# A change to a kernel

A Trainium2 kernel in raw Bass. Each change is traced through the code before it is run; then its result is given, and at the end why.

## The inputs

From the reference program:

~~~python
kernel_name = 'mk_vit_tower_d1_tok_img512_r4_0ab9c4'
~~~

The reference program's inputs, by name, type and shape:

~~~text
x: float32 [128, 3, 224, 224]
L0_tok_W: float32 [128, 2352]
L0_tok_b: float32 [128]
L0_tok_class_token: float32 [1, 128]
L0_tok_pos_embed: float32 [65, 128]
L0_attn_W_c: float32 [256, 128]
L0_ffn_ln_in_g: float32 [128]
L0_ffn_ln_in_b: float32 [128]
L0_ffn_router_w: float32 [128, 16]
L0_ffn_router_b: float32 [16]
L0_ffn_ew1: float32 [16, 128, 512]
L0_ffn_eb1: float32 [16, 512]
L0_ffn_ew2: float32 [16, 512, 128]
L0_ffn_eb2: float32 [16, 128]
L0_ffn_sw1: float32 [128, 256]
L0_ffn_sb1: float32 [256]
L0_ffn_sw2: float32 [256, 128]
L0_ffn_sb2: float32 [128]
L0_ffn_ff_ln_g: float32 [128]
L0_ffn_ff_ln_b: float32 [128]
L0_ffn_ff_w1: float32 [128, 512]
L0_ffn_ff_b1: float32 [512]
L0_ffn_ff_w2: float32 [512, 128]
L0_ffn_ff_b2: float32 [128]
~~~

## The kernel

This version passes the check below. Parts that the changes do not touch are left out, as marked.

~~~python
from contextlib import ExitStack
import numpy as np
import concourse.bass as bass
from concourse import mybir
F32 = mybir.dt.float32
F32R = mybir.dt.float32r
BF16 = mybir.dt.bfloat16
U32 = mybir.dt.uint32
I32 = mybir.dt.int32
ALU = mybir.AluOpType
ACT = mybir.ActivationFunctionType
AX = mybir.AxisListType
P = 128
D = 128
BATCH, CH, IMG, PATCH = 128, 3, 224, 28
NP = IMG // PATCH
SEQ = NP * NP
KROWS = CH * PATCH
# ... lines 19 to 21 left out
GTOK = GT * P
GIMG = GTOK // SEQ
GROUPS = PATCH_TILES // GT
TOKENS = TILES * P
E, DH, DS = 16, 512, 256
EC, SC = DH // P, DS // P
TOPK = 2
TEMP = 0.7
SHARED = 0.25
EPS = 1e-5
EROWS = 256
EH = EROWS // P
CAP = -(-TOKENS // EROWS) * EROWS + EROWS
# ... lines 35 to 44 stand in the diff
V_EB1, V_EB2 = 0, E * EC
V_SB1 = V_EB2 + E
V_SB2 = V_SB1 + SC
V_FB1 = V_SB2 + 1
V_FB2 = V_FB1 + EC
V_LG, V_LB, V_FG, V_FB, V_TB = V_FB2 + 1, V_FB2 + 2, V_FB2 + 3, V_FB2 + 4, V_FB2 + 5
V_END = V_TB + 1
def constants():
    c = np.zeros((P, C_END), np.float32)
    c[:, C_ID:C_ID + P] = np.eye(P)
    row = np.arange(P) % SEQ
    c[:, C_MASK:C_MASK + SEQ] = np.arange(SEQ)[None] < row[:, None]
# ... lines 57 to 64 left out
def build(nc, consts, x, tok_w, tok_b, cls_tok, pos, w_c, ln_g, ln_b, r_w, r_b, ew1, eb1, ew2, eb2,
          sw1, sb1, sw2, sb2, f_g, f_b, fw1, fb1, fw2, fb2, out):
    with ExitStack() as ctx:
        def sb(name, shape, dt=F32):
            return ctx.enter_context(nc.sbuf_tensor(name, shape, dt))
        def sem(name):
            return ctx.enter_context(nc.semaphore(name))
        def dram(name, shape, dt=F32):
            return nc.dram_tensor(name, shape, dt, kind="Internal").ap()
        z_rows = dram("z_rows", [ZROWS, D])
        y_rows = dram("y_rows", [EXPERT_TILES * EROWS, D])
        r_dram = dram("r_dram", [P, TILES, D])
        ht_dram = dram("ht_dram", [P, TILES, P])
        cst = sb("cst", [P, C_END])
        ident = cst[:, C_ID:C_ID + P]
        mask = cst[:, C_MASK:C_MASK + SEQ]
        iota = cst[:, C_IOTA:C_IOTA + E]
        pref = sb("pref", [P, P], BF16)
        ones = sb("ones", [P, P], BF16)
        neghalf = sb("neghalf", [P, 2 * GT])
        spare = sb("spare", [P, 1])
# ... lines 86 to 92 stand in the diff
        hcls = sb("hcls", [P, D])
        vcls = sb("vcls", [P, D])
        pos_all = sb("pos_all", [P, TILES * TOPK])
        w_all = sb("w_all", [P, TILES * TOPK])
        base = sb("base", [P, E])
        XCOLS = GIMG * NP * IMG
        XZ = XCOLS // 4
# ... lines 100 to 106 stand in the diff
            assert carved[0] <= 2 * XCOLS
            return region[:, carved[0] - n:carved[0]]
        W = EC * P
        w1b = [carve(W) for _ in range(4)]
        w2b = [carve(W).rearrange("p (c d) -> p c d", c=EC) for _ in range(4)]
        zin = [carve(EH * D).rearrange("p (h d) -> p h d", h=EH) for _ in range(4)]
        h2T = [carve(EROWS) for _ in range(2)]
        ehT = [carve(EC * EROWS).rearrange("p (c r) -> p c r", c=EC) for _ in range(2)]
        eyT = [carve(EROWS) for _ in range(2)]
        yout = [carve(EH * D).rearrange("p (h d) -> p h d", h=EH) for _ in range(2)]
        sw1_t = carve(DS)
        sw2_t = carve(SC * D).rearrange("p (c d) -> p c d", c=SC)
        fw1_t = carve(DH)
        fw2_t = carve(EC * D).rearrange("p (c d) -> p c d", c=EC)
        gat = [carve(GT * TOPK * D).rearrange("p (t k d) -> p t k d", t=GT, k=TOPK) for _ in range(2)]
        shs = carve(SC * GTOK).rearrange("p (c r) -> p c r", c=SC)
        shF = carve(GTOK)
        moe = carve(GT * D).rearrange("p (t d) -> p t d", t=GT)
        z4 = carve(GT * D).rearrange("p (t d) -> p t d", t=GT)
# ... lines 126 to 129 left out
        r_res = carve(TILES * D)
# ... lines 131 to 133 left out
        xf = sb("xf", [P, SLOTS * 2 * GTOK])
        xpair = [xf[:, u * 2 * GTOK:(u + 1) * 2 * GTOK].rearrange("p (t j) -> p t j", j=2) for u in range(SLOTS)]
# ... lines 136 to 139 left out
        def tm(name):
            return sb(name, [P, GT, D])
# ... lines 142 to 147 left out
        xs = sb("xs", [P, GIMG, SEQ])
# ... lines 149 to 197 left out
        zeros = sb("zeros", [P, EH * D])
        zsrc = zeros[:, :].rearrange("p (h d) -> p h d", h=EH)
        bank = [ctx.enter_context(nc.psum_tensor(f"bank{i}", [P, 512], F32)) for i in range(8)]
        def tiles_of(b, w=D):
            return bank[b][:, 0:GT * w].rearrange("p (t d) -> p t d", t=GT)
        pa = bank[0]
        t1, t2, s_ps, t3 = tiles_of(2), bank[3], tiles_of(1), bank[5]
        c_ps, w_ps, t4, t5 = bank[2], bank[3], tiles_of(4), bank[5]
        l_ps = bank[6][:, 0:GT * E].rearrange("p (t e) -> p t e", t=GT)
        p_ps = bank[7][:, 0:(GT + 1) * E].rearrange("p (t e) -> p t e", t=GT + 1)
        w_laid, pads_zeroed = sem("w_laid"), sem("pads_zeroed")
        ld_id, ld_const, ld_w = sem("ld_id"), sem("ld_const"), sem("ld_w")
        memset_done, dve_setup = sem("memset_done"), sem("dve_setup")
# ... lines 211 to 217 stand in the diff
        var1_ready, rstd1_ready, xh_ready, vp_ready = sem("var1_ready"), sem("rstd1_ready"), sem("xh_ready"), sem("vp_ready")
        t2_done, xT_ready, s_done, smax_ready = sem("t2_done"), sem("xT_ready"), sem("s_done"), sem("smax_ready")
        e_ready, a_ready, t3_done, aT_ready = sem("e_ready"), sem("a_ready"), sem("t3_done"), sem("aT_ready")
        c_done, cT_ready, w_done, th_ready = sem("c_done"), sem("cT_ready"), sem("w_done"), sem("th_ready")
        t4_done, var2_ready, rstd2_ready, z_ready = sem("t4_done"), sem("var2_ready"), sem("rstd2_ready"), sem("z_ready")
        r_ready, t5_done, hT_ready, l_done = sem("r_ready"), sem("t5_done"), sem("hT_ready"), sem("l_done")
        rs_ready = sem("rs_ready")
        gate_ready, gexp_ready, m2_ready, p_done, pos_ready = (
            sem("gate_ready"), sem("gexp_ready"), sem("m2_ready"), sem("p_done"), sem("pos_ready"))
        dve_step = sem("dve_step")
        r_free, hT_free = sem("r_free"), sem("hT_free")
        z_free = [sem(f"z_free{u}") for u in range(2)]
# ... lines 230 to 255 left out
        DVE_STEPS, DVE_STEPS3 = A_STEPS + R_STEPS, 3
        def bc(ap, shape):
            return ap.to_broadcast(shape)
        def groups(eng, first, last, body):
            assert (last - first) % 2 == 0
            with eng.Fori(0, (last - first) // 2) as i:
                for j in range(first, first + 2):
                    body(i * 2 + j, j % 2, i + j // 2)
        def one(body, g):
            body(g, g % 2, g // 2)
        def plain(eng):
            eng.sem_inc(wait_carried, 1)
# ... lines 268 to 274 stand in the diff
            if i >= SLOTS:
                eng.wait_ge(xpair_used, g * PAIRS + (i + 1 - SLOTS))
            elif not (isinstance(g, int) and g == 0):
                eng.wait_ge(xpair_used, (g - 1) * PAIRS + (max(range(i, PAIRS, SLOTS)) + 1))
        def zero_tails(eng, first):
            eng.wait_ge(tail_ready, 1)
            with eng.Fori(0, E // 8) as e:
                rows = [eng.value_load(tail[0:1, bass.ds(e * 4 + (first + n), 1)], min_val=0, max_val=ZROWS - EROWS)
                        for n in range(4)]
                for row in rows:
                    eng.dma_start(z_rows[bass.ds(row, EROWS)].rearrange("(h p) d -> p h d", p=P), zsrc)\
                       .then_inc(tails_zeroed, 16)
        block = ctx.enter_context(nc.Block())
        @block.sync
        def _(sp):
            def load_x(g, k):
                for b in range(GIMG):
                    dst = xb[k][0:KROWS].rearrange("p (b n w) -> p b n w", b=GIMG, n=NP)[:, b]
                    for c in range(CH):
                        src = x[bass.ds(g * GIMG + b, 1), c].rearrange("o (n y) w -> y (o n) w", y=PATCH)
                        sp.dma_start(dst[c:KROWS:CH], src).then_inc(x_loaded[k], 16)
            def reload_x(g, k):
                sp.wait_ge(xpair_used, (g - 1) * PAIRS)
                load_x(g, k)
            def stores(r, k, h, nt=GT):
                tile = r * GT - GT if nt == GT else PATCH_TILES
                sp.wait_ge(hT_ready, r + 1)
                sp.dma_start(ht_dram[:, bass.ds(tile, nt)],
                             hT[:, 0:nt * P].rearrange("p (t c) -> p t c", t=nt)).then_inc(hT_free, 16)
                sp.wait_ge(r_ready, r + 1)
# ... lines 305 to 314 stand in the diff
            def step(g, k, h):
                reload_x(g + 2, k)
                stores(g, k, h)
            reload_x(2, 0)
            stores(0, 0, 0, 1)
            groups(sp, 1, GROUPS - 3, step)
            one(step, GROUPS - 3)
            one(stores, GROUPS - 2)
            one(stores, GROUPS - 1)
            one(stores, GROUPS)
            zero_tails(sp, 0)
            def expert_weights(j, n):
# ... lines 327 to 342 left out
            sp.wait_ge(xpair_used, GROUPS * PAIRS)
            sp.wait_ge(tab_ready, 1)
            expert_weights(0, 0)
            rows = [first_row(j) for j in range(4)]
# ... lines 347 to 350 left out
            expert_rows(0, 0, rows[0])
            for j in range(1, 4):
                expert_rows(j, j, rows[j])
# ... lines 354 to 356 left out
            for dst, src in ((sw1_t, sw1), (sw2_t, sw2.rearrange("(c p) d -> p c d", p=P)), (fw1_t, fw1),
                             (fw2_t, fw2.rearrange("(c p) d -> p c d", p=P))):
                sp.dma_start(dst, src).then_inc(w3_loaded, 16)
# ... lines 360 to 366 left out
            sp.dma_start(r_res[:, PATCH_TILES * D:], r_dram[:, PATCH_TILES]).then_inc(r_loaded, 16)
# ... lines 368 to 374 left out
            def store_out(q, nt=GT):
                sp.wait_ge(out_ready, q + 2)
                res = r_res.rearrange("p (t d) -> p t d", d=D)
                for t in range(nt):
                    if nt == GT:
                        dst = out[bass.ds(q * GIMG + 2 * t, 2), 1:SEQ + 1]
                    else:
                        dst = out[:, 0]
                    sp.dma_start(dst, res[:, bass.ds(q * GT + t, 1)].rearrange("p o d -> p (o d)"))\
# ... lines 384 to 398 left out
        def _(act):
            loads = [(vecs[V_EB1:V_EB2], eb1.rearrange("e (c p) -> (e c) p", p=P)),
                     (vecs[V_EB2:V_SB1], eb2), (vecs[V_SB1:V_SB2], sb1.rearrange("(c p) -> c p", p=P)),
                     (vecs[V_SB2:V_FB1], sb2.unsqueeze(0)), (vecs[V_FB1:V_FB2], fb1.rearrange("(c p) -> c p", p=P)),
                     (vecs[V_FB2:V_LG], fb2.unsqueeze(0)), (vecs[V_LG:V_LB], ln_g.unsqueeze(0)),
                     (vecs[V_LB:V_FG], ln_b.unsqueeze(0)), (vecs[V_FG:V_FB], f_g.unsqueeze(0)),
                     (vecs[V_FB:V_TB], f_b.unsqueeze(0)), (vecs[V_TB:V_END], tok_b.unsqueeze(0)),
                     (pos_t[0:SEQ], pos[1:SEQ + 1]), (pos_t[SEQ:P], pos[1:SEQ + 1]),
                     (hcls[:, :], cls_tok[0].partition_broadcast(P)), (pos0, pos[0].partition_broadcast(P)),
                     (wc[:, :, :], w_c.rearrange("(k f) o -> f k o", k=2)), (rw[:, :], r_w),
                     (rb[:, :], r_b.partition_broadcast(P))]
            assert len(loads) == N_LOADS
# ... lines 411 to 421 stand in the diff
            act.wait_ge(setup_t, 2)
            act.activation(xclsT, bank[7][:, P:2 * P], ACT.Copy).then_inc(xclsT_ready, 1)
# ... lines 424 to 435 stand in the diff
            def take_x(g):
                act.wait_ge(t2_done, g + 1)
                act.activation(xT, t2[:, :], ACT.Copy)
                act.activation(xs[:, :, 0:SEQ - 1], t2[:, :].rearrange("p (i s) -> p i s", s=SEQ)[:, :, 0:SEQ - 1],
                               ACT.Copy).then_inc(xT_ready, 1)
            def take_z(g, k, h, nt=GT):
                if not (isinstance(g, int) and g == 0):
                    act.wait_ge(hT_free, g * 16)
                act.wait_ge(t5_done, g + 1)
                act.activation(hT[:, 0:nt * P], t5[:, 0:nt * P], ACT.Identity, scale=col(V_LG), bias=col(V_LB))\
                   .then_inc(hT_ready, 1)
            def take_r(g, k, h, nt=GT):
                if not (isinstance(g, int) and g == 0):
# ... lines 449 to 459 left out
            def take_a(g):
                act.wait_ge(t3_done, g + 1)
                act.activation(aT[:, :], t3[:, :], ACT.Copy).then_inc(aT_ready, 1)
            def take_c(g):
                act.wait_ge(c_done, g + 1)
                act.activation(cT[:, :], c_ps[:, :], ACT.Copy).then_inc(cT_ready, 1)
            def take_w(g, nt=GT):
                act.wait_ge(w_done, g + 1)
                act.activation(th[:, 0:nt * P], w_ps[:, 0:nt * P], ACT.Tanh, scale=0.5).then_inc(th_ready, 1)
            def body(g, k, h, ahead=2, nt=GT):
                def high(lo, hi):
                    if ahead:
                        copy_act(g + 1, 1 - k, h + k, lo, hi)
# ... lines 473 to 491 stand in the diff
                high_next(2, 3)
                take_w(g + 1)
                high_next(3, 4)
            take_w(0, 1)
            copy_act(0, 0, 0, 0, PAIRS)
            copy_act(1, 1, 0, 0, 1)
            take_patch(0)
            copy_act(1, 1, 0, 1, 4)
            body(0, 0, 0, nt=1)
            groups(act, 1, GROUPS - 3, body)
            one(body, GROUPS - 3)
            body(GROUPS - 2, 0, GROUPS // 2 - 1, ahead=1)
            body(GROUPS - 1, 1, GROUPS // 2 - 1, ahead=0)
# ... lines 505 to 508 left out
            def take_in(j, n):
                act.wait_ge(h2l_ready, j - 1) if n > 1 else None
                act.wait_ge(tin_done, j + 1)
                act.activation(h2T[n % 2], bank[0][:, 0:EROWS], ACT.Identity, scale=col(V_LG), bias=col(V_LB))\
                   .then_inc(h2T_ready, 1)
            def silus(j, n, ahead=True):
                ex = act.value_load(ejc[0:1, bass.ds(j, 1)], min_val=0, max_val=E - 1)
                bias = [cols[:, bass.ds(ex * EC + c, 1)] for c in range(EC)]
                for c in range(EC):
                    if c == 2 and ahead:
                        take_in(j + 1, n + 1)
                    act.wait_ge(up_done, j * EC + c + 1)
                    act.activation(ehT[n % 2][:, c], bank[1 + c][:, 0:EROWS], ACT.Silu, bias=bias[c])\
# ... lines 522 to 532 left out
            for j in range(EXPERT_TILES - 4, EXPERT_TILES):
                silus(j, j, ahead=j + 1 < EXPERT_TILES)
            def silu3(n, b, dst, bias, w):
                act.wait_ge(u_done, n + 1)
                act.activation(dst[:, 0:w], bank[b][:, 0:w], ACT.Silu, bias=bias).then_inc(u_used, 1)
# ... lines 538 to 540 left out
            def sh_out(q, nt=GT):
                act.wait_ge(shd_done, q + 1)
                act.activation(shF[:, 0:nt * P], bank[3][:, 0:nt * P], ACT.Identity, scale=SHARED, bias=sb2q[:, 0:1])\
                   .then_inc(shF_ready, 1)
            def z_in(q, nt=GT):
                act.wait_ge(tz_done, q + 1)
                act.activation(h4T[:, 0:nt * P], bank[5][:, 0:nt * P], ACT.Identity, scale=col(V_FG), bias=col(V_FB))
                act.activation(h4h[:, 0:nt * P], bank[5][:, 0:nt * P], ACT.Identity, scale=col(V_FG), bias=col(V_FB))\
# ... lines 549 to 552 left out
            def ff_out(q, nt=GT):
                act.wait_ge(ffd_done, q + 1)
                act.activation(oF[:, 0:nt * P], bank[4][:, 0:nt * P], ACT.Identity, bias=col(V_FB2)).then_inc(oF_ready, 1)
            def ht_high(q, k, h, nt=GT):
                act.wait_ge(ht_loaded[k], h * 16 + 16)
                act.activation(hth[:, 0:nt * P], ht3[k][:, 0:nt * P], ACT.Copy).then_inc(hth_ready, 1)
# ... lines 559 to 585 left out
        def _(pool):
            pool.memset(neghalf[:, :], -0.5).then_inc(memset_done, 1)
            def rstd(var_ready, n, dst, var, ready):
                pool.wait_ge(var_ready, n)
                pool.tensor_tensor(dst, var, neghalf[:, 0:var.shape[1]], ALU.pow).then_inc(ready, 1)
            pool.wait_ge(memset_done, 2)
            for u in range(2):
                at = E * CAP + u * EROWS
                pool.dma_start(z_rows[at:at + EROWS].rearrange("(h p) d -> p h d", p=P), zsrc).then_inc(z_free[u], 16)
# ... lines 595 to 618 left out
            pool.tensor_tensor(past, past, bc(dsh[:, :].unsqueeze(1), [P, TILES * TOPK, E]), ALU.mult)\
# ... lines 620 to 632 left out
            def gather(q, k, s, nt=GT):
                if s == 0:
                    pool.wait_ge(idx_ready, q + 1)
                if not (isinstance(q, int) and q < 2):
# ... lines 637 to 655 left out
            gather(2, 0, 0)
            step3(0, 0, 0)
            groups(pool, 1, GROUPS - 3, step3)
            step3(GROUPS - 3, 1, GROUPS // 2 - 2, a=1)
            step3(GROUPS - 2, 0, GROUPS // 2 - 1, b=1, a=0)
            step3(GROUPS - 1, 1, GROUPS // 2 - 1, b=0, a=0)
        @block.vector
        def _(dve):
            dve.memset(ones[:, :], 1.0)
            dve.memset(a_bd[:, :, :], 0.0)
            dve.memset(zeros[:, :], 0.0)
            dve.memset(one_e[:, :], 1.0)
# ... lines 668 to 679 stand in the diff
            def link(ins):
                n[0] += 1
                ins.then_inc(dve_setup, 1)
            def settle():
                dve.wait_ge(dve_setup, n[0])
            link(dve.tensor_copy(pref[:, :], cst[:, C_PREF:C_PREF + P]))
            link(dve.tensor_copy(base[:, :], cst[:, C_BASE:C_BASE + E]))
            link(dve.tensor_tensor(hcls[:, :], hcls[:, :], pos0, ALU.mult))
            settle()
            link(dve.bn_stats(st[:, 0], hcls[:, :]))
            settle()
            link(dve.bn_aggr(mv[:, 0], st[:, 0]))
# ... lines 692 to 701 left out
            def stats(src, nt, st, mv, link, settle):
                for t in range(nt):
                    ins = dve.bn_stats(st[:, t], src(t))
                settle(link(ins))
                plain(dve)
                for t in range(nt):
                    ins = dve.bn_aggr(mv[:, t], st[:, t])
                settle(link(ins))
            def normalise(dst, src, mv, scale, nt):
                for t in range(nt):
                    ins = dve.tensor_scalar(dst[:, t], src[:, t], mv[:, t, 0:1], scale[:, t:t + 1],
                                            ALU.subtract, ALU.mult)
                return ins
            mask3 = bc(mask.unsqueeze(1), [P, GT, SEQ])
            def attend_norm(g, k, link, settle):
# ... lines 717 to 729 stand in the diff
                slot = r * nk - nk if nt == GT else PATCH_TILES * TOPK
                def link(ins):
                    m[0] += 1
                    ins.then_inc(dve_step, 1)
# ... lines 734 to 753 stand in the diff
                src = h[1 - k][:, 0:nt] if nt == GT else hcls[:, :].unsqueeze(1)
                settle(link(dve.scalar_tensor_tensor(out=h2[:, 0:nt], in0=t4[:, 0:nt], scalar=0.5, in1=src,
                                                     op0=ALU.mult, op1=ALU.add)))
                stats(lambda t: h2[:, t], nt, st2, mv2, link, settle)
                dve.tensor_scalar(var2[:, 0:nt], mv2[:, 0:nt, 1], EPS, None, ALU.add)
                dve.tensor_scalar(var2[:, GT:GT + nt], mv2[:, 0:nt, 1], 1.0 + EPS, EPS * EPS, ALU.mult, ALU.add)\
                   .then_inc(var2_ready, 1)
                if attn:
                    dve.wait_ge(s_done, r + 1)
                    for i in range(2):
                        q = slice(i * SEQ, (i + 1) * SEQ)
                        ins = dve.tensor_tensor(s_t[q], s_ps[q, :, q], mask3[q], ALU.mult)
                    settle(link(ins))
# ... lines 767 to 773 stand in the diff
                                             in1=bc(vcls[:, :].unsqueeze(1), [P, GT, D]), op0=ALU.mult,
                                             op1=ALU.add).then_inc(vp_ready, 1)
                    dve.wait_ge(e_ready, r + 1)
                    settle(link(dve.tensor_reduce(sm[:, :], s_t[:, :, :], AX.X, ALU.add)))
                    link(dve.tensor_tensor(s_t[:, :, :], s_t[:, :, :], mask3, ALU.mult))
                    settle(link(dve.reciprocal(rsm[:, :], sm[:, :])))
                    for i in range(2):
# ... lines 781 to 794 stand in the diff
                for t in range(nt):
                    ins = dve.max(m8[:, t], lg[:, t])
                settle(link(ins))
                plain(dve)
                for t in range(nt):
                    ins = dve.max_index(i8[:, t], m8[:, t], lg[:, t])
                i8_step = link(ins)
                top = m8[:, 0:nt, 0:1]
                dve.tensor_tensor(d18[:, 0:nt, 0:E], lg[:, 0:nt], bc(top, [P, nt, E]), ALU.subtract)
                dve.tensor_tensor(d18[:, 0:nt, E:E + TOPK], m8[:, 0:nt, 0:TOPK], bc(top, [P, nt, TOPK]),
                                  ALU.subtract).then_inc(gate_ready, 1)
                settle(i8_step)
                settle(link(dve.tensor_copy(i2[:, 0:nk].rearrange("p (t k) -> p t k", k=TOPK), i8[:, 0:nt, 0:TOPK])))
                settle(link(dve.tensor_tensor(oh[:, 0:nk], bc(iota.unsqueeze(1), [P, nk, E]),
# ... lines 809 to 815 stand in the diff
                base4 = bc(base[:, :].unsqueeze(1), [P, nt, E])
                for s in range(TOPK):
                    ins = dve.tensor_tensor(pp[:, 0:nt, s], p_ps[:, 0:nt], base4, ALU.add)
                pp_step = link(ins)
                settle(gsm_step)
                gsm_step = link(dve.reciprocal(rgsm[:, 0:nt], gsm[:, 0:nt]))
                settle(pp_step)
# ... lines 823 to 829 stand in the diff
                settle(pp_step)
# ... lines 831 to 842 stand in the diff
            body(GROUPS - 2, 0, GROUPS // 2 - 1, ahead=1)
            body(GROUPS - 1, 1, GROUPS // 2 - 1, ahead=0)
            body(GROUPS, 0, GROUPS // 2, attn=False, ahead=0)
            dve.wait_ge(dve_step, GROUPS * DVE_STEPS + R_STEPS)
            dve.tensor_copy(tail[:, :], base[0:1, :]).then_inc(tail_ready, 1)
            n[0] = 0
            def tlink(ins):
                n[0] += 1
                ins.then_inc(tab_step, 1)
                dve.wait_ge(tab_step, n[0])
            ebase = cst[:, C_BASE:C_BASE + E]
            tlink(dve.tensor_tensor(cnt[:, :], base[:, :], ebase, ALU.subtract))
# ... lines 855 to 868 left out
            tlink(dve.tensor_scalar(ejc[:, :], bank[6][0:1, 0:EXPERT_TILES], float(E - 1), None, ALU.min))
            dve.tensor_copy(rowj[:, :], bank[6][0:1, P:P + EXPERT_TILES]).then_inc(tab_ready, 1)
            grid = [P, TILES * TOPK, E]
            dve.tensor_tensor(past, bc(pos_all[:, :].unsqueeze(2), grid), bc(ebase.unsqueeze(1), grid), ALU.is_ge)\
               .then_inc(past_ready, 1)
            dve.wait_ge(tab_ready, 1)
            def down_bias(j, n):
# ... lines 876 to 878 left out
                dve.tensor_scalar(eyT[n % 2], bank[5 + n % 2][:, 0:EROWS], bias, None, ALU.add).then_inc(eyT_ready, 1)
            def rows_out(j, n, h_):
                if n > 1:
                    dve.wait_ge(y_free[n % 2], h_ * 16)
                dve.wait_ge(tout_done, j + 1)
                dve.tensor_copy(yout[n % 2], bank[7][:, 0:EROWS].rearrange("p (h d) -> p h d", h=EH)).then_inc(yout_ready, 1)
# ... lines 885 to 896 left out
            def step2(j, n, q=0):
                static = isinstance(j, int)
# ... lines 899 to 915 left out
            for w, high, low in ((fw1_t, fw1h, fw1l), (sw1_t, sw1h, sw1l)):
                tlink(dve.tensor_copy(high, w))
                dve.tensor_tensor(low, w, high, ALU.subtract).then_inc(fw_parts, 1)
# ... lines 919 to 932 left out
            def mix0(q, k, h_, nt=GT):
                dve.wait_ge(gathered[0][k], h_ * (16 * GT) + 16 * nt)
                dve.wait_ge(tsh_done, q + 1)
                if not (isinstance(q, int) and q == 0):
                    dve.wait_ge(z4_ready, q)
                add_rows(q, k, 0, nt, mix0_done)
            def step_of(q, at):
                dve.wait_ge(dve_step3, q * DVE_STEPS3 + at)
            def mix1(q, k, h_, nt=GT):
                dve.wait_ge(gathered[1][k], h_ * (16 * GT) + 16 * nt)
# ... lines 943 to 949 left out
            def norm(q, nt=GT):
# ... lines 951 to 957 left out
                res = r_res[:, bass.ds(q * GTOK, nt * D)].rearrange("p (t d) -> p t d", t=nt)
# ... lines 959 to 962 left out
            def z_out(q, nt=GT):
                dve.wait_ge(rstd4_ready, q + 1)
                if not (isinstance(q, int) and q == 0):
# ... lines 966 to 968 left out
            def out3(q, nt=GT):
                dve.wait_ge(tout3_done, q + 1)
                res = r_res[:, bass.ds(q * GTOK, nt * D)].rearrange("p (t d) -> p t d", t=nt)
# ... lines 972 to 975 left out
            def step3(q, k, h_, out=GT, m1=GT, m2=GT, m3=GT, sh3=GT):
# ... lines 977 to 986 left out
                if m2:
                    mix0(q + 2, k, h_ + 1, m2)
                    mix1(q + 2, k, h_ + 1, m2)
# ... lines 990 to 1007 left out
            mix0(1, 1, 0)
            mix1(1, 1, 0)
            mix_stats(1)
            step3(0, 0, 0, out=0)
            groups(dve, 1, GROUPS - 3, step3)
            step3(GROUPS - 3, 1, GROUPS // 2 - 2, m3=1, sh3=1)
            step3(GROUPS - 2, 0, GROUPS // 2 - 1, m2=1, m3=0, sh3=0)
            step3(GROUPS - 1, 1, GROUPS // 2 - 1, m1=1, m2=0, m3=0, sh3=0)
            step3(GROUPS, 0, GROUPS // 2, m1=0, m2=0, m3=0, sh3=0)
            out3(GROUPS, 1)
        @block.tensor
# ... lines 1019 to 1040 stand in the diff
                    ins = pe.transpose(dst(t), src(t), ident)
                ins.then_inc(done, 1)
            def scores(g):
                pe.wait_ge(xT_ready, g + 1)
                for t in range(GT):
                    ins = pe.matmul(s_ps[:, t], xT[:, t * P:(t + 1) * P],
                                    xs[:, 2 * t:2 * t + 2].rearrange("p i s -> p (i s)"), start=True, stop=True)
                ins.then_inc(s_done, 1)
            def context(g):
                pe.wait_ge(vp_ready, g + 1)
                pe.wait_ge(aT_ready, g + 1)
                for t in range(GT):
# ... lines 1053 to 1077 left out
            def body(g, k, h, ahead=True, nt=GT):
                def patches(lo, hi):
                    if ahead:
                        patch(g + 1, lo, hi)
                pe.wait_ge(hF_ready, g + 1)
                transposes(lambda t: t1[:, t], lambda t: hF[:, t * P:(t + 1) * P], GT, t1_done)
                patches(0, 1)
                t_th(g, nt)
                patches(1, 3)
                pe.wait_ge(xh_ready, g + 1)
                transposes(lambda t: t2[:, t * P:(t + 1) * P], lambda t: xh[:, t], GT, t2_done)
                patches(3, 4)
                scores(g)
                patches(4, 7)
                pe.wait_ge(a_ready, g + 1)
                transposes(lambda t: t3[:, t * P:(t + 1) * P], lambda t: a_bd[:, t], GT, t3_done)
                patches(7, 8)
                context(g)
# ... lines 1096 to 1104 stand in the diff
            pe.wait_ge(ld_const, 16 * N_LOADS)
            pe.transpose(bank[7][:, 0:V_END], vecs, ident[0:V_END, 0:V_END]).then_inc(setup_t, 1)
            pe.wait_ge(cols_ready, 1)
# ... lines 1108 to 1114 stand in the diff
            patch(0, 0, PAIRS)
            body(0, 0, 0, nt=1)
            groups(pe, 1, GROUPS - 1, body)
            body(GROUPS - 1, 1, GROUPS // 2 - 1, ahead=False)
            t_th(GROUPS)
            t_zz(GROUPS, 0)
            gates(GROUPS, 0)
            ranks(GROUPS)
            pe.wait_ge(ejt_ready, 1)
            for c in range(2):
                ins = pe.transpose(bank[6][0:1, c * P:(c + 1) * P], ejt[:, c:c + 1], ident)
            ins.then_inc(tej_done, 1)
            def t_in(j, n, h):
# ... lines 1128 to 1130 left out
                for i in range(EH):
                    ins = pe.transpose(bank[0][:, i * P:(i + 1) * P], zin[n % 4][:, i], ident)
                ins.then_inc(tin_done, 1)
            def t_out(j, n):
# ... lines 1135 to 1137 left out
                for i in range(EH):
                    ins = pe.transpose(bank[7][:, i * P:(i + 1) * P], eyT[n % 2][:, i * P:(i + 1) * P], ident)
                ins.then_inc(tout_done, 1)
            def up(j, n, h):
# ... lines 1142 to 1144 left out
                for c in range(EC):
                    if n > 0:
                        pe.wait_ge(eh_ready, j * EC + (c + 1 - EC))
                    for i, (w, v) in enumerate(terms):
                        ins = pe.matmul(bank[1 + c][:, 0:EROWS], w[n % 2][:, c * P:(c + 1) * P], v[n % 2],
                                        start=i == 0, stop=i == len(terms) - 1)
                    ins.then_inc(up_done, 1)
            def down(j, n, h):
                pe.wait_ge(w2_loaded[n % 4], h * 16 + 16)
                for c in range(EC):
                    pe.wait_ge(eh_ready, j * EC + c + 1)
                    ins = pe.matmul(bank[5 + n % 2][:, 0:EROWS], w2b[n % 4][:, c], ehT[n % 2][:, c],
                                    start=c == 0, stop=c == EC - 1)
                ins.then_inc(down_done, 1)
            def step2(j, n, h, first=0):
                if not (isinstance(j, int) and j + 1 >= EXPERT_TILES):
                    t_in(j + 1, n + 1, h + (n % 4 + 1) // 4)
                if not (isinstance(j, int) and j >= EXPERT_TILES):
                    up(j, n, h)
                if n - 2 >= first:
                    t_out(j - 2, n - 2)
                if n - 1 >= first and not (isinstance(j, int) and j > EXPERT_TILES):
# ... lines 1167 to 1175 left out
            def in_parts(dst, c, terms, nt):
                for i, (w, v) in enumerate(terms):
                    ins = pe.matmul(dst, w[:, c * P:(c + 1) * P], v[:, 0:nt * P], start=i == 0, stop=i == len(terms) - 1)
                ins.then_inc(u_done, 1)
            def sh_up(q, n, nt=GT):
                pe.wait_ge(htl_ready, q + 1)
                for c in range(SC):
                    if not (isinstance(n, int) and n + c < 3):
                        pe.wait_ge(u_used, n + c - 2)
                    in_parts(bank[(4 + c) % 3][:, 0:nt * P], c, ((sw1h, hth), (sw1h, htl), (sw1l, hth)), nt)
            def sh_down(q, n, nt=GT):
                pe.wait_ge(u_used, n)
                for c in range(SC):
                    ins = pe.matmul(bank[3][:, 0:nt * P], sw2_t[:, c], shs[:, c, 0:nt * P], start=c == 0, stop=c == SC - 1)
                ins.then_inc(shd_done, 1)
            def t_sh(q, nt=GT):
                pe.wait_ge(shF_ready, q + 1)
                transposes(lambda t: bank[6][:, t * P:(t + 1) * P], lambda t: shF[:, t * P:(t + 1) * P], nt, tsh_done)
            def t_z(q, nt=GT):
                pe.wait_ge(z4_ready, q + 1)
                transposes(lambda t: bank[5][:, t * P:(t + 1) * P], lambda t: z4[:, t], nt, tz_done)
            def ff_up(q, n, nt=GT):
                pe.wait_ge(h4l_ready, q + 1)
                for c in range(EC):
                    if c > 1:
                        pe.wait_ge(u_used, n + (c - 3))
                    in_parts(bank[FF_BANK[c]][:, 0:nt * P], c, ((fw1h, h4h), (fw1h, h4l), (fw1l, h4h)), nt)
            def ff_down(q, n, nt, sh2, z1):
                for c in range(EC):
                    pe.wait_ge(u_used, n + c + 1)
                    ins = pe.matmul(bank[4][:, 0:nt * P], fw2_t[:, c], ffs[:, c, 0:nt * P], start=c == 0, stop=c == EC - 1)
# ... lines 1207 to 1212 left out
            def t_out3(q, nt=GT):
                pe.wait_ge(oF_ready, q + 1)
                pe.wait_ge(out_ready, q + 1)
                transposes(lambda t: bank[7][:, t * P:(t + 1) * P], lambda t: oF[:, t * P:(t + 1) * P], nt, tout3_done)
# ... lines 1217 to 1248 left out
def kernel(**inputs):
# ... lines 1250 to 1257 left out
    for name, a in arrays.items():
        args.append(nc.dram_tensor(name, a.shape, _mybir.dt.from_np(a.dtype), kind="ExternalInput").ap())
    out = nc.dram_tensor("out_0", (BATCH, SEQ + 1, D), _mybir.dt.float32, kind="ExternalOutput").ap()
# ... lines 1261 to 1263 left out
~~~

## The check

Each version is built for the chip and then run in the instruction-level simulator with its race detector on. The run must end, and the outputs must be finite and agree with the reference within bounds. A version can fail by a data race, a semaphore race, a deadlock, NaN or inf, wrong values, a read of memory that it has not written, or a refusal by the build. The simulator fills memory that was never written with NaN and refuses most reads of bytes that still belong to an earlier tile.

## Change 1, to the kernel above

~~~diff
--- before.py
+++ after.py
@@ -35,10 +35,14 @@
 EXPERT_TILES = (TOKENS * TOPK + E * (EROWS - 1)) // EROWS
 SPARE_TILES = EXPERT_TILES - TOKENS * TOPK // EROWS
 ZROWS = E * CAP + SPARE_TILES * EROWS
-PAIRS = PATCH // 2
+MAIN = 21
+BLOCKS = ((0, 32), (32, 64), (64, KROWS))
+EXTRA = PATCH - MAIN
+W_TILES = -(-MAIN // 4)
+FOURTH = 96
+assert MAIN == len(BLOCKS) * EXTRA
+PAIRS = -(-MAIN // 2)
 SLOTS = 5
-BY_DVE = (2,5,8,11,)
-BY_ACT = tuple(i for i in range(PAIRS) if i not in BY_DVE)
 N_LOADS = 18
 C_ID, C_MASK, C_CLS, C_KEEP, C_IOTA, C_PREF, C_BASE, C_TILE = 0, 128, 192, 193, 194, 210, 338, 354
 C_END = C_TILE + 1
@@ -86,7 +90,7 @@
         cols = sb("cols", [P, V_END])
         sb2q = sb("sb2q", [P, 1])
         pos_t = sb("pos_t", [P, D])
-        wp = sb("wp", [P, PATCH, D])
+        wp = sb("wp", [P, MAIN, D])
         wc = sb("wc", [P, 2, D])
         rw = sb("rw", [P, E])
         rb = sb("rb", [P, E])
@@ -100,7 +104,8 @@
         region = sb("region", [P, 2 * XCOLS])
         xb = [region[:, u * XCOLS:(u + 1) * XCOLS] for u in range(2)]
         wnat = region[:, XCOLS:XCOLS + CH * PATCH * PATCH].rearrange("h (c y x) -> h c y x", c=CH, y=PATCH)
-        wlaid = region[:, XCOLS + CH * PATCH * PATCH:XCOLS + 2 * CH * PATCH * PATCH].rearrange("h (y c x) -> h y c x", c=CH, x=PATCH)
+        wlaid = region[:, XCOLS + CH * PATCH * PATCH:XCOLS + CH * PATCH * PATCH + P * MAIN]\
+            .rearrange("h (r s) -> h r s", s=MAIN)
         carved = [0]
         def carve(n):
             carved[0] += n
@@ -211,7 +216,8 @@
         cls_var, cls_rstd, xcls_ready = sem("cls_var"), sem("cls_rstd"), sem("xcls_ready")
         setup_t, wp_t = sem("setup_t"), sem("wp_t")
         cols_ready, xclsT_ready = sem("cols_ready"), sem("xclsT_ready")
-        xact_ready, xdve_ready, xpair_used = sem("xact_ready"), sem("xdve_ready"), sem("xpair_used")
+        xact_ready, block_moved, xpair_used = sem("xact_ready"), sem("block_moved"), sem("xpair_used")
+        gap_zeroed = sem("gap_zeroed")
         wp_ready = sem("wp_ready")
         x_loaded = [sem(f"x_loaded{u}") for u in range(2)]
         hF_ready, t1_done, h_ready = sem("hF_ready"), sem("t1_done"), sem("h_ready")
@@ -268,7 +274,11 @@
         def col(n):
             return cols[:, n:n + 1]
         def pixels(k, i):
-            return xb[k][0:KROWS].rearrange("p (t x) -> p t x", x=PATCH)[:, :, 2 * i:2 * i + 2]
+            return xb[k].rearrange("p (t x) -> p t x", x=PATCH)[:, :, 2 * i:2 * i + 2]
+        def block_parts(k, n):
+            lo, hi = BLOCKS[n]
+            buf = xb[k].rearrange("p (t x) -> p t x", x=PATCH)
+            return buf[FOURTH:FOURTH + hi - lo, :, n * EXTRA:(n + 1) * EXTRA], buf[lo:hi, :, MAIN:PATCH]
         def pair_of(i):
             return xpair[i % SLOTS]
         def wait_slot(eng, g, i):
@@ -305,10 +315,17 @@
                 sp.dma_start(r_dram[:, bass.ds(tile, nt)], rr[:, 0:nt]).then_inc(r_free, 16)
             sp.dma_start(cst[:, :], consts).then_inc(ld_id, 16)
             sp.dma_start(wnat, tok_w.rearrange("h (c y x) -> h c y x", c=CH, y=PATCH)).then_inc(ld_w, 16)
+            def zero_gaps(k):
+                for lo, hi in ((KROWS, FOURTH), (FOURTH + BLOCKS[-1][1] - BLOCKS[-1][0], P)):
+                    n = zeros.shape[1]
+                    dst = xb[k][lo:hi].rearrange("p (r c) -> p r c", c=n)
+                    sp.dma_start(dst, zeros[lo:hi, :].unsqueeze(1).to_broadcast([hi - lo, XCOLS // n, n])).then_inc(gap_zeroed, 16)
             load_x(0, 0)
-            sp.wait_ge(wp_t, PATCH // 4)
+            sp.wait_ge(memset_done, 2)
+            zero_gaps(0)
+            sp.wait_ge(wp_t, W_TILES)
+            zero_gaps(1)
             load_x(1, 1)
-            sp.wait_ge(memset_done, 2)
             for s in range(2, SPARE_TILES):
                 at = E * CAP + s * EROWS
                 sp.dma_start(z_rows[at:at + EROWS].rearrange("(h p) d -> p h d", p=P), zsrc).then_inc(spare_zeroed, 16)
@@ -411,11 +428,13 @@
             for dst, src in loads:
                 act.dma_start(dst, src).then_inc(ld_const, 16)
             act.wait_ge(ld_w, 16)
-            act.activation(wlaid[:, :, CH - 1], wnat[:, CH - 1], ACT.Copy).then_inc(w_laid, 1)
-            act.wait_ge(pads_zeroed, 2)
-            for b in range(PATCH // 4):
+            act.wait_ge(pads_zeroed, 1)
+            for c in range(1, CH):
+                act.activation(wlaid[:, c:KROWS:CH], wnat[:, c, :, 0:MAIN], ACT.Copy).then_inc(w_laid, 1)
+            for b in range(W_TILES):
+                n = min(4, MAIN - 4 * b)
                 act.wait_ge(wp_t, b + 1)
-                act.activation(wp[0:KROWS, 4 * b:4 * b + 4].rearrange("p x h -> p (x h)"), bank[b][0:KROWS, :], ACT.Copy)\
+                act.activation(wp[:, 4 * b:4 * b + n].rearrange("p x h -> p (x h)"), bank[b][:, 0:n * P], ACT.Copy)\
                    .then_inc(wp_ready, 1)
             act.wait_ge(setup_t, 1)
             act.activation(cols[:, :], bank[7][:, 0:V_END], ACT.Copy).then_inc(cols_ready, 1)
@@ -424,12 +443,12 @@
             act.activation(xs[:, :, SEQ - 1], bank[7][:, P:P + GIMG], ACT.Copy)
             act.wait_ge(cols_ready, 1)
             def copy_act(g, k, h, lo, hi):
-                if lo == 0:
-                    act.wait_ge(x_loaded[k], h * (16 * GIMG * CH) + 16 * GIMG * CH)
                 for i in range(lo, hi):
-                    if i in BY_ACT:
-                        wait_slot(act, g, i)
-                        act.activation(pair_of(i)[0:KROWS], pixels(k, i), ACT.Copy).then_inc(xact_ready, 1)
+                    for n in range(len(BLOCKS)):
+                        if 2 * i <= n * EXTRA < 2 * i + 2:
+                            act.wait_ge(block_moved, g * len(BLOCKS) + (n + 1))
+                    wait_slot(act, g, i)
+                    act.activation(pair_of(i), pixels(k, i), ACT.Copy).then_inc(xact_ready, 1)
             def take_patch(g):
                 act.wait_ge(xpair_used, g * PAIRS + PAIRS)
                 act.activation(hF[:, :], pa[:, :], ACT.Identity, bias=col(V_TB)).then_inc(hF_ready, 1)
@@ -473,19 +492,17 @@
                 def high_next(lo, hi):
                     if ahead > 1:
                         copy_act(g + 2, k, h + 1, lo, hi)
-                high(4, 7)
+                high(4, 6)
                 take_x(g)
-                high(7, 9)
+                high(6, 8)
                 take_s(g)
-                high(9, 10)
+                high(8, 10)
                 take_a(g)
-                high(10, 11)
+                high(10, PAIRS)
                 take_c(g)
                 take_z(g, k, h, nt)
-                high(11, 12)
                 take_r(g, k, h, nt)
                 route_b(g, nt)
-                high(12, 14)
                 high_next(0, 2)
                 if ahead:
                     take_patch(g + 1)
@@ -668,12 +685,18 @@
             for buf in (var1, var2):
                 dve.memset(buf[:, :], 1.0)
             dve.memset(rstd2[:, :], 1.0).then_inc(memset_done, 1)
-            for buf in (wp[64:P], xf[64:P]):
-                dve.memset(buf, 0.0).then_inc(pads_zeroed, 1)
-            dve.wait_ge(pads_zeroed, 2)
+            dve.memset(wlaid, 0.0).then_inc(pads_zeroed, 1)
+            dve.wait_ge(pads_zeroed, 1)
             dve.wait_ge(ld_w, 16)
-            for c in range(CH - 1):
-                dve.tensor_copy(wlaid[:, :, c], wnat[:, c]).then_inc(w_laid, 1)
+            dve.tensor_copy(wlaid[:, 0:KROWS:CH], wnat[:, 0, :, 0:MAIN]).then_inc(w_laid, 1)
+            for j, (lo, hi) in enumerate(BLOCKS):
+                for c in range(CH):
+                    first = lo + (c - lo) % CH
+                    rows = len(range(first, hi, CH))
+                    y = (first - c) // CH
+                    at = FOURTH + first - lo
+                    dve.tensor_copy(wlaid[:, at:at + CH * (rows - 1) + 1:CH, j * EXTRA:(j + 1) * EXTRA],
+                                    wnat[:, c, y:y + rows, MAIN:PATCH]).then_inc(w_laid, 1)
             dve.wait_ge(ld_id, 16)
             dve.wait_ge(ld_const, 16 * N_LOADS)
             n = [0]
@@ -717,13 +740,13 @@
                 dve.wait_ge(h_ready, g + 1)
                 stats(lambda t: h[k][:, t], GT, st, mv, link, settle)
                 dve.tensor_scalar(var1[:, :], mv[:, :, 1], EPS, None, ALU.add).then_inc(var1_ready, 1)
-            def copy_dve(g, k, h, lo, hi):
-                for i in range(lo, hi):
-                    if i in BY_DVE:
-                        if i == BY_DVE[0]:
-                            dve.wait_ge(x_loaded[k], h * (16 * GIMG * CH) + 16 * GIMG * CH)
-                        wait_slot(dve, g, i)
-                        dve.tensor_copy(pair_of(i)[0:KROWS], pixels(k, i)).then_inc(xdve_ready, 1)
+            def move_block(g, k, h, n):
+                if n == 0:
+                    if isinstance(g, int) and g < 2:
+                        dve.wait_ge(gap_zeroed, 32 * (g + 1))
+                    dve.wait_ge(x_loaded[k], h * (16 * GIMG * CH) + 16 * GIMG * CH)
+                dst, src = block_parts(k, n)
+                dve.tensor_copy(dst, src).then_inc(block_moved, 1)
             def body(r, k, h_, nt=GT, attn=True, ahead=2):
                 m = [0]
                 nk = nt * TOPK
@@ -734,20 +757,21 @@
                     return m[0]
                 def settle(n):
                     dve.wait_ge(dve_step, r * DVE_STEPS + n)
-                def low(lo, hi):
+                def move(n):
                     if ahead:
-                        copy_dve(r + 1, 1 - k, h_ + k, lo, hi)
+                        move_block(r + 1, 1 - k, h_ + k, n)
+                def move_next(n):
+                    if ahead > 1:
+                        move_block(r + 2, k, h_ + 1, n)
                 if attn:
                     dve.wait_ge(t1_done, r + 1)
                     dve.tensor_tensor(h[k][:, :, :], t1, bc(pos_t[:, :].unsqueeze(1), [P, GT, D]), ALU.mult)\
                        .then_inc(h_ready, 1)
                     attend_norm(r, k, link, settle)
-                low(3, 4)
-                low(4, 5)
                 if attn:
                     dve.wait_ge(rstd1_ready, r + 1)
                     normalise(xh, h[k], mv, rstd1, GT).then_inc(xh_ready, 1)
-                low(5, 6)
+                move(2)
                 dve.wait_ge(t4_done, r + 1)
                 if not (isinstance(r, int) and r == 0):
                     dve.wait_ge(r_ready, r)
@@ -767,7 +791,6 @@
                     settle(link(dve.tensor_reduce(mx[:, :], s_t[:, :, :], AX.X, ALU.max)))
                     dve.tensor_tensor(s_t[:, :, :], s_t[:, :, :], bc(mx[:, :].unsqueeze(2), [P, GT, SEQ]),
                                       ALU.subtract).then_inc(smax_ready, 1)
-                low(6, 7)
                 if attn:
                     dve.wait_ge(xh_ready, r + 1)
                     dve.scalar_tensor_tensor(out=vp[:, :, :], in0=xh[:, :, :], scalar=cst[:, C_KEEP:C_KEEP + 1],
@@ -781,14 +804,12 @@
                         q = slice(i * SEQ, (i + 1) * SEQ)
                         ins = dve.tensor_tensor(a_bd[q, :, q], s_t[q], bc(rsm[q, :].unsqueeze(2), [SEQ, GT, SEQ]), ALU.mult)
                     ins.then_inc(a_ready, 1)
-                low(7, 8)
                 dve.wait_ge(rstd2_ready, r + 1)
                 dve.wait_ge(z_free[k], h_ * (16 * TOPK * GT) + 16 - (0 if k == 1 or nt == 1 else 16 * TOPK * (GT - 1)))
                 normalise(z[k], h2, mv2, rstd2[:, GT:2 * GT], nt).then_inc(z_ready, 1)
                 link(dve.tensor_scalar(rs1[:, 0:nt], rstd2[:, 0:nt], 1.0, None, ALU.add))
                 settle(link(dve.tensor_tensor(rs2[:, 0:nt], mv2[:, 0:nt, 0], rstd2[:, 0:nt], ALU.mult)))
                 dve.tensor_scalar(rs2[:, 0:nt], rs2[:, 0:nt], -1.0, 0.5, ALU.mult, ALU.add).then_inc(rs_ready, 1)
-                low(8, 10)
                 dve.wait_ge(l_done, r + 1)
                 settle(link(dve.tensor_tensor(lg[:, 0:nt], l_ps[:, 0:nt], bc(rb[:, :].unsqueeze(1), [P, nt, E]), ALU.add)))
                 plain(dve)
@@ -809,7 +830,6 @@
                                               bc(i2[:, 0:nk].unsqueeze(2), [P, nk, E]), ALU.is_equal)))
                 oh4 = oh[:, 0:nk].rearrange("p (t k) e -> p t k e", k=TOPK)
                 dve.tensor_tensor(m2[:, 0:nt], oh4[:, :, 0], oh4[:, :, 1], ALU.add).then_inc(m2_ready, 1)
-                low(10, 12)
                 dve.wait_ge(gexp_ready, r + 1)
                 gsm_step = link(dve.tensor_reduce(gsm[:, 0:nt], d18[:, 0:nt, 0:E], AX.X, ALU.add))
                 dve.wait_ge(p_done, r + 1)
@@ -823,7 +843,7 @@
                 link(dve.tensor_tensor(base[:, :], base[:, :], p_ps[:, nt], ALU.add))
                 pk = pp[:, 0:nt].rearrange("p t k e -> p (t k) e")
                 pp_step = link(dve.tensor_tensor(pk, pk, oh[:, 0:nk], ALU.mult))
-                low(12, 13)
+                move_next(0)
                 settle(gsm_step)
                 w_out = w_all[:, bass.ds(slot, nk)].rearrange("p (t k) -> p t k", k=TOPK)
                 dve.tensor_tensor(w_out, d18[:, 0:nt, E:E + TOPK], bc(rgsm[:, 0:nt].unsqueeze(2), [P, nt, TOPK]), ALU.mult)
@@ -831,12 +851,12 @@
                 settle(link(dve.tensor_reduce(posf[:, 0:nk], pk, AX.X, ALU.add)))
                 dve.tensor_copy(pos_all[:, bass.ds(slot, nk)], posf[:, 0:nk])
                 dve.tensor_copy(posg[k][:, 0:nk], posf[:, 0:nk]).then_inc(pos_ready, 1)
-                low(13, 14)
-                if ahead > 1:
-                    copy_dve(r + 2, k, h_ + 1, 0, 3)
+                move_next(1)
                 assert m[0] == A_STEPS * attn + R_STEPS, m[0]
-            copy_dve(0, 0, 0, 0, PAIRS)
-            copy_dve(1, 1, 0, 0, 3)
+            for j in range(len(BLOCKS)):
+                move_block(0, 0, 0, j)
+            for j in range(2):
+                move_block(1, 1, 0, j)
             body(0, 0, 0, nt=1)
             groups(dve, 1, GROUPS - 3, body)
             one(body, GROUPS - 3)
@@ -1019,22 +1039,17 @@
         def _(pe):
             pe.wait_ge(ld_id, 16)
             pe.wait_ge(memset_done, 2)
-            pe.wait_ge(w_laid, CH)
-            for px in range(PATCH):
-                ins = pe.transpose(bank[px // 4][0:KROWS, (px % 4) * P:(px % 4 + 1) * P],
-                                   wlaid[:, :, :, px].rearrange("h y c -> h (y c)"), ident)
-                if px % 4 == 3:
+            pe.wait_ge(w_laid, CH + CH * len(BLOCKS))
+            for s in range(MAIN):
+                ins = pe.transpose(bank[s // 4][:, (s % 4) * P:(s % 4 + 1) * P], wlaid[:, :, s], ident)
+                if s % 4 == 3 or s == MAIN - 1:
                     ins.then_inc(wp_t, 1)
             WARM = 3
             def patch(g, lo, hi):
                 for i in range(lo, hi):
-                    if i in BY_ACT:
-                        pe.wait_ge(xact_ready, g * len(BY_ACT) + (BY_ACT.index(i) + 1))
-                    else:
-                        pe.wait_ge(xdve_ready, g * len(BY_DVE) + (BY_DVE.index(i) + 1))
-                    for j in range(2):
-                        px = 2 * i + j
-                        ins = pe.matmul(pa[:, :], wp[:, px], pair_of(i)[:, :, j], start=px == 0, stop=px == PATCH - 1)
+                    pe.wait_ge(xact_ready, g * PAIRS + (i + 1))
+                    for s in range(2 * i, min(2 * i + 2, MAIN)):
+                        ins = pe.matmul(pa[:, :], wp[:, s], pair_of(i)[:, :, s % 2], start=s == 0, stop=s == MAIN - 1)
                     ins.then_inc(xpair_used, 1)
             def transposes(dst, src, nt, done):
                 for t in range(nt):
@@ -1096,9 +1111,8 @@
                 t_zz(g, k, nt)
                 patches(8, 9)
                 gates(g, k, nt)
-                patches(9, 11)
+                patches(9, PAIRS)
                 ranks(g, nt)
-                patches(11, PAIRS)
                 pe.matmul(w_ps[:, :], wc[:, 1], xT[:, :], start=True, stop=False)
                 pe.wait_ge(cT_ready, g + 1)
                 pe.matmul(w_ps[:, :], wc[:, 0], cT[:, :], start=False, stop=True).then_inc(w_done, 1)
@@ -1108,7 +1122,7 @@
             pe.wait_ge(xcls_ready, 1)
             pe.transpose(bank[7][:, P:2 * P], xcls, ident).then_inc(setup_t, 1)
             pe.wait_ge(xclsT_ready, 1)
-            pe.wait_ge(wp_ready, PATCH // 4)
+            pe.wait_ge(wp_ready, W_TILES)
             pe.matmul(w_ps[:, 0:P], wc[:, 1], xclsT, start=True, stop=True).then_inc(w_done, 1)
             for _ in range(WARM):
                 pe.matmul(bank[1][:, :], a_bd[:, 0], a_bd[:, :].rearrange("p t d -> p (t d)"), start=True, stop=True)
~~~

### Trace

1. Hunks in order.
- Constants: MAIN=21, BLOCKS, EXTRA=7, W_TILES=6, FOURTH=96, PAIRS from 14 to 11; BY_DVE and BY_ACT go.
- `wp` shrinks to [P, 21, D]; `wlaid` becomes [h, 128, 21].
- Semaphores: `xdve_ready` goes; `block_moved` and `gap_zeroed` arrive.
- `pixels` takes all 128 partitions; `block_parts` is new.
- SP: `zero_gaps(0)`, `zero_gaps(1)`, and the `memset_done` wait moved up.
- ACT: wlaid copies, 6 wp copies, `copy_act` for every pair, new split in body.
- DVE: memset of wlaid replaces the memsets of wp and xf; ten copies; `move_block` replaces `copy_dve`.
- PE: 21 transposes, one `xact_ready` wait per pair, up to two matmuls per pair.

2. Sizes. KROWS = 84, XCOLS = 8*8*224 = 14336. wnat takes 2352 columns of xb[1], wlaid the next 128*21 = 2688, ending at 5040. They do not overlap, so the memset of wlaid cannot damage the ld_w transfer.

3. Are the weight rows right? Row 3y+c gets channel c, line y for pixels 0..20. Block 1, c=0: first = 33, y = 11, 11 rows; c=1: 34, y = 11, 10 rows; c=2: 32, y = 10, 11 rows; total 32. Block 2: firsts 66, 64, 65 with 6, 7, 7 rows, total 20, each ending at y=28. Block 0 gives 11+11+10 = 32. Destination rows 96+first-lo and columns 7j..7j+6 match `block_parts`. The mapping is consistent.

4. Does `w_laid` add up? ACT gives 2, DVE 1+9 = 10, total 12; PE waits `CH + CH * len(BLOCKS)` = 12, so every increment is required. Both writers first wait `pads_zeroed` >= 1. `wp_t` rises at s=3, 7, 11, 15, 19, 20: six. ACT raises `wp_ready` six times, the last with n=1 from bank[5], and PE waits 6. This closes.

5. Does zeroing wp matter? All 128 partitions of wp come from transposes, and wlaid rows 84..95 and 116..127 are zero from the memset. xf is no longer zeroed, but each pair copy now writes all 128 partitions before PE reads them.

6. Slots and pairs. Pair 10 uses slot 0 and waits for g*11+6, which is pair 5 used; the next group's pair 0 waits for 11 uses of the prior group. PE waits g*11+i+1. In body r, pairs 4..10 of r+1 are copied, then 0..3 of r+2. Each `patch` range 0..11 is covered by 0-1, 1-3, 3-4, 4-7, 7-8, 8-9, 9-11. Counts agree.

7. Can the block waits deadlock? Pair 0 needs move 0, pair 3 (columns 6,7) needs move 1, pair 7 (14,15) needs move 2. In body r DVE does move(2) for r+1 after xh; ACT meets pair 7 after take_x. `move_next(0)` follows p_done; PE's ranks follow patches(9, 11), fed by `high(10, PAIRS)`, which ACT issues before `high_next(0, 2)`. x_loaded for r+2 needs xpair_used (r+1)*11, already reached. No cycle shows.

8. Can a move overwrite something ACT still reads? The move for r+2 waits for its x load, whose reload waits until PE used all eleven pairs of group r, hence after ACT's reads of xb[k]. The moves' own source reads precede pairs 0, 3 and 7, so the reload cannot overtake them either. Ordered.

9. Is `gap_zeroed` sound? `zero_gaps(k)` issues two DMAs of +16. DVE waits `32 * (g + 1)`: 32 for xb[0], 64 for xb[1]. SP issues zero_gaps(1) after `sp.wait_ge(wp_t, W_TILES)`, but does not wait for the first pair's completion. The Trainium skill's DMA page says DMAs through one queue are not completion-ordered and that two in flight sharing a semaphore can fill each other's count. So 32 might be met partly by the second pair's increments. It is a possible semaphore race; the wait at 64 is total and is sound.

10. Who writes each byte that `pixels` now reads? `act.activation(pair_of(i), pixels(k, i), ACT.Copy)` takes partitions 0..127, x columns 2i and 2i+1. For xb[0], group 0:
- partitions 0..83: load_x, all 28 columns;
- 84..95 and 116..127: zero_gaps, all columns;
- 96..127: moves 0 and 1, columns 0..13;
- 96..115: move 2, columns 14..20.

11. Last pair: i=10 reads columns 20 and 21. Who writes column 21 on partitions 96..115? Zeroing skips those partitions: the second range is (96+20, 128) = (116, 128). The moves end at 3*7 = 21 exclusive, thus column 20. load_x stops at partition 83. wnat and wlaid lie in xb[1] only. No printed line writes that column in xb[0]. The prior code read only `[0:KROWS]`, so it had no such need.

12. Does PE's trimming save it? `range(20, min(22, 21))` gives only s=20, so the second half of pair 10 never enters a matmul and no output would be altered. The ACT copy itself still reads the bytes, in the first `copy_act(0, 0, 0, 0, PAIRS)`, on every schedule. The simulator filled them with NaN, and the check counts a read of unwritten memory as a failure.

13. Other operands: the zero DMA source is [hi-lo, 56, 256] with 56*256 = 14336, matching; the zeros buffer is memset before `memset_done`. The move copies have one input, starting at partition 0, 32 or 64 and writing at 96, with 32 or 20 partitions. Acceptable.

14. Weighing: weight layout, counts and ordering mostly hold. The shared gap semaphore is a possible race, earlier in the program; the read of column 21 on partitions 96..115 of xb[0] by pair 10 is certain. The forecast is that the run stops at that never-written read, with the semaphore race the main alternative.

Verdict before the run: it reads memory that it has not written, or goes out of bounds (chance of passing: 10 in 100).

### Result

The version failed with a semaphore race.

~~~text
SemaphoreRace: DVE (I-3104) waits for semaphore $117 gap_zeroed >= 32, which can be met by SP (I-79) (incremented it to 16), SP (I-80) (incremented it to 32) and also by SP (I-82) (incremented it to 48), SP (I-83) (incremented it to 64): on hardware the wait may pass after either.
~~~

## Trying a fix

Step 9 found this: DVE's `gap_zeroed >= 32` counts I-79 and I-80, from `zero_gaps(0)`, while I-82 and I-83, from `zero_gaps(1)`, are ordered after neither. SP must await the first zeroing. Steps 10 to 12 hold too: column 21 on partitions 96..115 needs zeroing in both buffers.

~~~diff
--- before.py
+++ after.py
@@ -317,12 +317,12 @@
             sp.dma_start(wnat, tok_w.rearrange("h (c y x) -> h c y x", c=CH, y=PATCH)).then_inc(ld_w, 16)
             def zero_gaps(k):
-                for lo, hi in ((KROWS, FOURTH), (FOURTH + BLOCKS[-1][1] - BLOCKS[-1][0], P)):
-                    n = zeros.shape[1]
-                    dst = xb[k][lo:hi].rearrange("p (r c) -> p r c", c=n)
-                    sp.dma_start(dst, zeros[lo:hi, :].unsqueeze(1).to_broadcast([hi - lo, XCOLS // n, n])).then_inc(gap_zeroed, 16)
+                n = zeros.shape[1]
+                dst = xb[k][KROWS:P].rearrange("p (r c) -> p r c", c=n)
+                sp.dma_start(dst, zeros[KROWS:P, :].unsqueeze(1).to_broadcast([P - KROWS, XCOLS // n, n])).then_inc(gap_zeroed, 16)
             load_x(0, 0)
             sp.wait_ge(memset_done, 2)
             zero_gaps(0)
             sp.wait_ge(wp_t, W_TILES)
+            sp.wait_ge(gap_zeroed, 16)
             zero_gaps(1)
             load_x(1, 1)
@@ -744,5 +744,5 @@
                 if n == 0:
                     if isinstance(g, int) and g < 2:
-                        dve.wait_ge(gap_zeroed, 32 * (g + 1))
+                        dve.wait_ge(gap_zeroed, 16 * (g + 1))
                     dve.wait_ge(x_loaded[k], h * (16 * GIMG * CH) + 16 * GIMG * CH)
                 dst, src = block_parts(k, n)
~~~

Each buffer now has one zeroing DMA of 16. SP issues the second after the first has landed, so DVE's wait for 16 has one source and its wait for 32 is the total. Partitions 84..127 are zeroed whole, which covers column 21; the moves overwrite part of that only after the wait. The new SP wait depends on nothing later. Remaining risk is an ordering fault that the first error hid, perhaps in left-out lines. Chance of passing: 84 in 100.

The patched version passed the check.

The run confirms that the message is gone; the patched version was not run on a chip, and no run tested the zeroing of column 21 alone. The patch cures the race, giving up the overlap of the first zeroing with `zero_gaps(1)` and `load_x(1, 1)`. "SP must await the first zeroing" is too strong: a semaphore per buffer would do. So is "needs zeroing": trimming pair 10's copy to column 20 would do.

## Why change 1 failed

An increment that a wait does not count but that could also meet it must be ordered after that wait or after the increments it counts. The Trainium skill's DMA page gives the chip's reason: each gap DMA has 12 partitions and so 12 engines, the other 4 increments come at once, and the second pair can give 8 early. A late zero write could then erase moved columns on partitions 116 to 127. Before, loads had `x_loaded[k]` and copies read `[0:KROWS]`.

The trace in hindsight. Step 9 found the fault and step 14 misranked it. It called the semaphore "a possible race" and put the unwritten column above it as "certain". The check objects to any unordered increment that the wait does not count but that could also meet it, whatever the timing.

The code also shows which of the wait and the read comes first. ACT's pair 0 waits `block_moved`, which DVE raises only after its `gap_zeroed` wait, so the read at pair 10 lies behind the raced wait.

Steps 11 and 12 still hold on the printed lines, but no run stopped at that read: the first run ended at the race, and the patched version zeroes the column as well. The recounts in steps 3, 4 and 6 come out the same. Step 5 is wrong in one detail: rows 116 to 127 of `wlaid` are zero only in slices 14 to 20, because blocks 0 and 1 fill rows 96 to 127 in slices 0 to 13. Its conclusion stands, since the memset and the copies together write every row.

To carry over. When a change lets DMAs for two buffers raise one semaphore, check that the second buffer's increments are ordered after the first buffer's increments or after the wait that counts only those; if they are ordered after neither, that intermediate wait is a fault on every schedule for this checker.
